# DLRM tower: whole-tile evacuation of the dot products, double-buffered small ids, a lagged startup pipeline and a rescheduled last MLP round

A Trainium2 kernel in raw Bass, reviewed for correctness before it was run.

## The reference

~~~python
import numpy as np
import jax
import jax.numpy as jnp
def _softmax(x, axis=-1):
    return jax.nn.softmax(x, axis=axis)
def _gelu(x):
    return jax.nn.gelu(x, approximate=True)
def _silu(x):
    return jax.nn.silu(x)
def _sigmoid(x):
    return jax.nn.sigmoid(x)
def _layernorm(x, axis=-1, eps=1e-05):
    m = jnp.mean(x, axis=axis, keepdims=True)
    v = jnp.var(x, axis=axis, keepdims=True)
    return (x - m) / jnp.sqrt(v + eps)
def _scatter_add(tgt, idx, src, axis=0):
    return tgt.at[idx].add(src)
def _segment_sum(src, seg, n):
    return jax.ops.segment_sum(src, seg, n)
kernel_name = 'mk_dlrm_tower_d1_rec_r8_15f584'
def setup_inputs(seed: int=0):
    np.random.seed(seed)
    _w = jnp.asarray
    def _rec_inputs():
        import jax
        import jax.numpy as jnp
        _tk = jax.random.key(seed)
        dense_ctx = jax.random.normal(jax.random.fold_in(_tk, 190), (512, 16), jnp.float32)
        ids = jnp.stack([jax.random.randint(jax.random.fold_in(_tk, 200 + f), (512,), 0, v, jnp.int32) for f, v in enumerate([1000, 12500, 1250, 1250, 1250, 1000, 12500, 12500, 1000, 1000, 1250, 1250, 12500, 1000, 1250, 12500, 12500, 1000, 1250, 1000, 12500, 12500, 1000, 1250, 1250, 1000, 1250, 1000, 1000, 1000, 1000, 1250])], axis=1)
        tbl_0 = 0.05 * jax.random.normal(jax.random.fold_in(_tk, 500 + 0), (1000, 256), jnp.float32)
        tbl_1 = 0.05 * jax.random.normal(jax.random.fold_in(_tk, 500 + 1), (12500, 256), jnp.float32)
        tbl_2 = 0.05 * jax.random.normal(jax.random.fold_in(_tk, 500 + 2), (1250, 256), jnp.float32)
        tbl_3 = 0.05 * jax.random.normal(jax.random.fold_in(_tk, 500 + 3), (1250, 256), jnp.float32)
        tbl_4 = 0.05 * jax.random.normal(jax.random.fold_in(_tk, 500 + 4), (1250, 256), jnp.float32)
        tbl_5 = 0.05 * jax.random.normal(jax.random.fold_in(_tk, 500 + 5), (1000, 256), jnp.float32)
        tbl_6 = 0.05 * jax.random.normal(jax.random.fold_in(_tk, 500 + 6), (12500, 256), jnp.float32)
        tbl_7 = 0.05 * jax.random.normal(jax.random.fold_in(_tk, 500 + 7), (12500, 256), jnp.float32)
        tbl_8 = 0.05 * jax.random.normal(jax.random.fold_in(_tk, 500 + 8), (1000, 256), jnp.float32)
        tbl_9 = 0.05 * jax.random.normal(jax.random.fold_in(_tk, 500 + 9), (1000, 256), jnp.float32)
        tbl_10 = 0.05 * jax.random.normal(jax.random.fold_in(_tk, 500 + 10), (1250, 256), jnp.float32)
        tbl_11 = 0.05 * jax.random.normal(jax.random.fold_in(_tk, 500 + 11), (1250, 256), jnp.float32)
        tbl_12 = 0.05 * jax.random.normal(jax.random.fold_in(_tk, 500 + 12), (12500, 256), jnp.float32)
        tbl_13 = 0.05 * jax.random.normal(jax.random.fold_in(_tk, 500 + 13), (1000, 256), jnp.float32)
        tbl_14 = 0.05 * jax.random.normal(jax.random.fold_in(_tk, 500 + 14), (1250, 256), jnp.float32)
        tbl_15 = 0.05 * jax.random.normal(jax.random.fold_in(_tk, 500 + 15), (12500, 256), jnp.float32)
        tbl_16 = 0.05 * jax.random.normal(jax.random.fold_in(_tk, 500 + 16), (12500, 256), jnp.float32)
        tbl_17 = 0.05 * jax.random.normal(jax.random.fold_in(_tk, 500 + 17), (1000, 256), jnp.float32)
        tbl_18 = 0.05 * jax.random.normal(jax.random.fold_in(_tk, 500 + 18), (1250, 256), jnp.float32)
        tbl_19 = 0.05 * jax.random.normal(jax.random.fold_in(_tk, 500 + 19), (1000, 256), jnp.float32)
        tbl_20 = 0.05 * jax.random.normal(jax.random.fold_in(_tk, 500 + 20), (12500, 256), jnp.float32)
        tbl_21 = 0.05 * jax.random.normal(jax.random.fold_in(_tk, 500 + 21), (12500, 256), jnp.float32)
        tbl_22 = 0.05 * jax.random.normal(jax.random.fold_in(_tk, 500 + 22), (1000, 256), jnp.float32)
        tbl_23 = 0.05 * jax.random.normal(jax.random.fold_in(_tk, 500 + 23), (1250, 256), jnp.float32)
        tbl_24 = 0.05 * jax.random.normal(jax.random.fold_in(_tk, 500 + 24), (1250, 256), jnp.float32)
        tbl_25 = 0.05 * jax.random.normal(jax.random.fold_in(_tk, 500 + 25), (1000, 256), jnp.float32)
        tbl_26 = 0.05 * jax.random.normal(jax.random.fold_in(_tk, 500 + 26), (1250, 256), jnp.float32)
        tbl_27 = 0.05 * jax.random.normal(jax.random.fold_in(_tk, 500 + 27), (1000, 256), jnp.float32)
        tbl_28 = 0.05 * jax.random.normal(jax.random.fold_in(_tk, 500 + 28), (1000, 256), jnp.float32)
        tbl_29 = 0.05 * jax.random.normal(jax.random.fold_in(_tk, 500 + 29), (1000, 256), jnp.float32)
        tbl_30 = 0.05 * jax.random.normal(jax.random.fold_in(_tk, 500 + 30), (1000, 256), jnp.float32)
        tbl_31 = 0.05 * jax.random.normal(jax.random.fold_in(_tk, 500 + 31), (1250, 256), jnp.float32)
        _rk = jax.random.fold_in(_tk, 7)
        W_top1 = 0.0441942 * jax.random.normal(jax.random.fold_in(_tk, 801), (512, 512), jnp.float32)
        W_top2 = 0.0441942 * jax.random.normal(jax.random.fold_in(_tk, 802), (512, 256), jnp.float32)
        W_top3 = 0.0625 * jax.random.normal(jax.random.fold_in(_tk, 803), (256, 1), jnp.float32)
        b_top1 = jnp.zeros((512,), jnp.float32)
        b_top2 = jnp.zeros((256,), jnp.float32)
        return (dense_ctx, ids, tbl_0, tbl_1, tbl_2, tbl_3, tbl_4, tbl_5, tbl_6, tbl_7, tbl_8, tbl_9, tbl_10, tbl_11, tbl_12, tbl_13, tbl_14, tbl_15, tbl_16, tbl_17, tbl_18, tbl_19, tbl_20, tbl_21, tbl_22, tbl_23, tbl_24, tbl_25, tbl_26, tbl_27, tbl_28, tbl_29, tbl_30, tbl_31, W_top1, b_top1, W_top2, b_top2, W_top3)
    dense_ctx, ids, tbl_0, tbl_1, tbl_2, tbl_3, tbl_4, tbl_5, tbl_6, tbl_7, tbl_8, tbl_9, tbl_10, tbl_11, tbl_12, tbl_13, tbl_14, tbl_15, tbl_16, tbl_17, tbl_18, tbl_19, tbl_20, tbl_21, tbl_22, tbl_23, tbl_24, tbl_25, tbl_26, tbl_27, tbl_28, tbl_29, tbl_30, tbl_31, W_top1, b_top1, W_top2, b_top2, W_top3 = _rec_inputs()
    def _L0_rec_setup():
        import jax, jax.numpy as jnp
        import numpy as np
        B, N, D = (1024, 32, 256)
        key = jax.random.key(seed)
        x = jax.random.normal(key, (B, N, D), dtype=jnp.float32)
        return {'x': x}
    _L0_rec_all = _L0_rec_setup()
    _L0_rec_in = {k: v for k, v in _L0_rec_all.items() if k in ()}
    del _L0_rec_all
    return {'dense_ctx': dense_ctx, 'ids': ids, 'tbl_0': tbl_0, 'tbl_1': tbl_1, 'tbl_2': tbl_2, 'tbl_3': tbl_3, 'tbl_4': tbl_4, 'tbl_5': tbl_5, 'tbl_6': tbl_6, 'tbl_7': tbl_7, 'tbl_8': tbl_8, 'tbl_9': tbl_9, 'tbl_10': tbl_10, 'tbl_11': tbl_11, 'tbl_12': tbl_12, 'tbl_13': tbl_13, 'tbl_14': tbl_14, 'tbl_15': tbl_15, 'tbl_16': tbl_16, 'tbl_17': tbl_17, 'tbl_18': tbl_18, 'tbl_19': tbl_19, 'tbl_20': tbl_20, 'tbl_21': tbl_21, 'tbl_22': tbl_22, 'tbl_23': tbl_23, 'tbl_24': tbl_24, 'tbl_25': tbl_25, 'tbl_26': tbl_26, 'tbl_27': tbl_27, 'tbl_28': tbl_28, 'tbl_29': tbl_29, 'tbl_30': tbl_30, 'tbl_31': tbl_31, 'W_top1': W_top1, 'b_top1': b_top1, 'W_top2': W_top2, 'b_top2': b_top2, 'W_top3': W_top3}
def reference(dense_ctx, ids, tbl_0, tbl_1, tbl_2, tbl_3, tbl_4, tbl_5, tbl_6, tbl_7, tbl_8, tbl_9, tbl_10, tbl_11, tbl_12, tbl_13, tbl_14, tbl_15, tbl_16, tbl_17, tbl_18, tbl_19, tbl_20, tbl_21, tbl_22, tbl_23, tbl_24, tbl_25, tbl_26, tbl_27, tbl_28, tbl_29, tbl_30, tbl_31, W_top1, b_top1, W_top2, b_top2, W_top3):
    import jax
    import jax.numpy as jnp
    def _L0_rec_ref(x):
        import jax, jax.numpy as jnp
        import numpy as np
        B, N, D = (1024, 32, 256)
        b, n, d = x.shape
        iu, ju = jnp.triu_indices(n, k=1)
        dots = jnp.einsum('bnd,bmd->bnm', x, x)
        return dots[:, iu, ju]
    e = jnp.stack([tbl_0[ids[:, 0]], tbl_1[ids[:, 1]], tbl_2[ids[:, 2]], tbl_3[ids[:, 3]], tbl_4[ids[:, 4]], tbl_5[ids[:, 5]], tbl_6[ids[:, 6]], tbl_7[ids[:, 7]], tbl_8[ids[:, 8]], tbl_9[ids[:, 9]], tbl_10[ids[:, 10]], tbl_11[ids[:, 11]], tbl_12[ids[:, 12]], tbl_13[ids[:, 13]], tbl_14[ids[:, 14]], tbl_15[ids[:, 15]], tbl_16[ids[:, 16]], tbl_17[ids[:, 17]], tbl_18[ids[:, 18]], tbl_19[ids[:, 19]], tbl_20[ids[:, 20]], tbl_21[ids[:, 21]], tbl_22[ids[:, 22]], tbl_23[ids[:, 23]], tbl_24[ids[:, 24]], tbl_25[ids[:, 25]], tbl_26[ids[:, 26]], tbl_27[ids[:, 27]], tbl_28[ids[:, 28]], tbl_29[ids[:, 29]], tbl_30[ids[:, 30]], tbl_31[ids[:, 31]]], axis=1)
    z = _L0_rec_ref(e)
    z = z.reshape(z.shape[0], -1)
    h = jnp.concatenate([z, dense_ctx], axis=1)
    h = jnp.maximum(h @ W_top1 + b_top1, 0.0)
    h = jnp.maximum(h @ W_top2 + b_top2, 0.0)
    y = h @ W_top3
    return y
_drawn_inputs = setup_inputs
def setup_inputs(seed=0):
    import zlib
    import numpy as np
    out = dict(_drawn_inputs(seed))
    spreads = {'b_top1': (0.0, 0.1), 'b_top2': (0.0, 0.1)}
    factors = {}
    for name, (base, spread) in spreads.items():
        noise = np.random.default_rng([zlib.crc32(name.encode()), seed]).standard_normal(out[name].shape)
        drawn = base * np.exp(spread * noise) if base else spread * noise
        out[name] = jnp.asarray(drawn.astype(out[name].dtype))
    for name, factor in factors.items():
        out[name] = (out[name] * factor).astype(out[name].dtype)
    return out
~~~

## The kernel before

This version passed the check below.

~~~python
from contextlib import ExitStack
import numpy as np
import concourse.bass as bass
from concourse import mybir
F32 = mybir.dt.float32
F32R = mybir.dt.float32r
I32 = mybir.dt.int32
ALU = mybir.AluOpType
ACT = mybir.ActivationFunctionType
P = 128
Q = 32
QUADS = P // Q
N_FIELDS = 32
LOOKED_UP = 4
GROUP = P // N_FIELDS
BATCH = 8
HALF = BATCH // 2
SAMPLES = BATCH * GROUP
BLOCK = 128
BATCHES = BLOCK // SAMPLES
UNIT = 2
PER_GATHER = P // SAMPLES
GATHERS = (N_FIELDS - LOOKED_UP) // PER_GATHER
FILLS = (GATHERS + 1) // 2
SLOTS = BATCHES * GATHERS
JJ = N_FIELDS // QUADS
ACT_SAMPLES = 1
FILL_BANKS = [f % 3 for f in range(15)] + [1]
ROUND = {"layer1": [2, 3, 4, 6, 7, 8, 9, 10], "relu1": 11, "layer2": [13, 14], "relu2": 15, "layer3": 15}
LAST_ROUND = {"layer1": [2, 2, 3, 3, 4, 4, 5, 5], "relu1": 6, "layer2": [], "relu2": None, "layer3": None}
AHEAD = 2
RING = 2 * AHEAD
def build_tower(nc, table, ids, small_tables, small_ids, chunk_rows, dense, w1, w1d, b1, w2, b2, w3, out):
    D = table.shape[1]
    DC = D // P
    B = out.shape[1]
    NB = B // BLOCK
    NM = NB * BATCHES
    H1, H2 = w1.shape[2], w2.shape[2]
    N1, N2 = H1 // P, H2 // P
    KR, CHUNKS = chunk_rows.shape
    assert N_FIELDS == Q and GROUP == QUADS and DC == 2 and CHUNKS % 2 == 0
    TWOS = LOOKED_UP * CHUNKS // 2
    assert FILLS == BATCH // 2 == LOOKED_UP and BATCHES == 2 * UNIT and len(FILL_BANKS) == BATCHES * FILLS == TWOS
    with ExitStack() as ctx:
        def sb(name, shape, dt=F32):
            return ctx.enter_context(nc.sbuf_tensor(name, shape, dt))
        def bank(name):
            return ctx.enter_context(nc.psum_tensor(name, [P, 512], F32))
        def sem(name):
            return ctx.enter_context(nc.semaphore(name))
        ids_sb = sb("ids_sb", [P, 2, NM * GATHERS], I32)
        row_ids = sb("row_ids", [P, NM * GATHERS], I32)
        ident = sb("ident", [P, P])
        small_ids_sb = sb("small_ids_sb", [KR, LOOKED_UP, B], I32)
        chunk_rows_sb = sb("chunk_rows_sb", [KR, CHUNKS])
        small_sb = sb("small_sb", [KR, 2, CHUNKS, D])
        high = sb("high", [KR, RING, D], F32R)
        low = sb("low", [KR, RING, D], F32R)
        one_hot = sb("one_hot", [KR, RING, B], F32R)
        kept = sb("kept", [P, DC, B, LOOKED_UP])
        rows = sb("rows", [P, SLOTS, D])
        xt = sb("xt", [P, BATCHES, DC, 2, SAMPLES, N_FIELDS], F32R)
        squares = sb("squares", [P, 2, UNIT * BATCH, N_FIELDS])
        pairs = sb("pairs", [P, NB, JJ, BLOCK])
        dense_sb = sb("dense_sb", [dense.shape[0], B])
        w1d_sb = sb("w1d_sb", [dense.shape[0], H1])
        w1_sb = sb("w1_sb", [P, JJ, H1])
        w2_sb = sb("w2_sb", [P, N1, H2])
        w3_sb = sb("w3_sb", [P, N2])
        b1_sb = sb("b1_sb", [P, N1])
        b2_sb = sb("b2_sb", [P, N2])
        h1 = sb("h1", [P, N1, BLOCK])
        h2 = sb("h2", [P, N2, BLOCK])
        y = sb("y", [1, B])
        xt_ps = [bank(f"xt_ps{n}") for n in range(3)]
        dots_ps = [ctx.enter_context(nc.psum_tensor(f"dots_ps{n}", [P, HALF, 2, P], F32)) for n in range(2)]
        found_ps = [[dots_ps[n][:, c * 2:(c + 1) * 2, :, :].rearrange("p g h s -> p (g h s)") for c in range(DC)]
                    for n in range(2)]
        mlp_ps = bank("mlp_ps")
        loop_ps = [mlp_ps[:, n * BLOCK:(n + 1) * BLOCK] for n in range(N1)]
        last_l1_ps = [ps[:, 0:BLOCK] for ps in (*xt_ps, mlp_ps)]
        last_l2_ps = [ps[:, 0:BLOCK] for ps in found_ps[0]]
        last_l3_ps = found_ps[1][0][0:1, 0:BLOCK]
        ids_in = sem("ids_in")
        small_in = [[sem(f"small_in{k}_{c}") for c in range(0, CHUNKS, 2)] for k in range(LOOKED_UP)]
        small_ids_in = [sem(f"small_ids_in{k}") for k in range(LOOKED_UP)]
        chunk_rows_in = sem("chunk_rows_in")
        weights_in = sem("weights_in")
        biases_in = sem("biases_in")
        ident_zeroed = sem("ident_zeroed")
        ident_set = sem("ident_set")
        ids_ready = sem("ids_ready")
        high_ready = sem("high_ready")
        low_ready = sem("low_ready")
        one_hot_ready = sem("one_hot_ready")
        chunk_used = sem("chunk_used")
        found_kept = sem("found_kept")
        gathered = [sem(f"gathered{n}") for n in range(SLOTS)]
        transposed = sem("transposed")
        a_ready = sem("a_ready")
        b_ready = sem("b_ready")
        kept_a_ready = sem("kept_a_ready")
        kept_b_ready = sem("kept_b_ready")
        dots_done = sem("dots_done")
        aa_taken = sem("aa_taken")
        dots_taken = sem("dots_taken")
        moved_act = sem("moved_act")
        moved_dve = sem("moved_dve")
        l1_done = sem("l1_done")
        h1_ready = sem("h1_ready")
        l2_done = sem("l2_done")
        h2_ready = sem("h2_ready")
        l3_done = sem("l3_done")
        y_ready = sem("y_ready")
        stored = sem("stored")
        def earlier(b, n, by):
            return (b, n - by) if n >= by else (b - 1, n - by + BATCHES)
        def before_first(b):
            return isinstance(b, int) and b < 0
        def is_first(b):
            return isinstance(b, int) and b == 0
        def xt_fill(n, part, u):
            fields = min(2, GATHERS - 2 * u) * PER_GATHER
            at = 2 * PER_GATHER * u
            return xt[:, n, :, part, :, at:at + fields].rearrange("d c s f -> d c f s"), fields
        def fill_ps(n, u, fields):
            ps = xt_ps[FILL_BANKS[n * FILLS + u]][:]
            return ps.rearrange("d (c f s) -> d c f s", c=DC, s=SAMPLES)[:, :, 0:fields, :]
        def square(n, h, s, product):
            at = (n % UNIT) * BATCH + h * HALF
            return (squares[Q * s:Q * (s + 1), n // UNIT, at:at + HALF, :],
                    dots_ps[h][Q * s:Q * (s + 1), :, product, Q * s:Q * (s + 1)])
        def unit_to_move(b, n, u):
            if u == 0:
                b, n = earlier(b, n, 1)
            return (b if n == 3 else b - 1, 1 - n // 2, (u - 1) % FILLS) if n % UNIT and not before_first(b if n == 3 else b - 1) else None
        def moves(b, unit, of, part, parts):
            todo = []
            for s in (range(ACT_SAMPLES), range(ACT_SAMPLES, GROUP))[of]:
                for q in range(QUADS):
                    col = s * Q + unit * UNIT * BATCH
                    to = pairs[Q * q:Q * (q + 1), b, :, col:col + UNIT * BATCH]
                    todo.append((to, squares[Q * s:Q * (s + 1), unit, :, JJ * q:JJ * (q + 1)].rearrange("i g j -> i j g")))
            return todo[part * len(todo) // parts:(part + 1) * len(todo) // parts]
        block = ctx.enter_context(nc.Block())
        @block.sync
        def _(sp):
            sp.dma_start(ids_sb[:], ids).then_inc(ids_in, 16)
            for k in range(LOOKED_UP):
                if k:
                    sp.dma_start(small_ids_sb[:, k, :],
                                 small_ids[:, k, :].to_broadcast([KR, B])).then_inc(small_ids_in[k], 16)
                if k >= 2:
                    sp.wait_ge(high_ready, (k - 1) * CHUNKS // 2)
                    sp.wait_ge(low_ready, (k - 1) * CHUNKS // 2)
                for c in range(0, CHUNKS, 2):
                    sp.dma_start(small_sb[:, k % 2, c:c + 2, :],
                                 small_tables[k][:, c:c + 2, :]).then_inc(small_in[k][c // 2], 16)
            for to, source in ((b1_sb, b1), (b2_sb, b2), (w3_sb, w3)):
                sp.dma_start(to[:], source).then_inc(biases_in, 16)
            for j in range(JJ):
                sp.dma_start(w1_sb[:, j, :], w1[:, j, :]).then_inc(weights_in, 16)
            sp.dma_start(w1d_sb[:], w1d).then_inc(weights_in, 16)
            sp.dma_start(w2_sb[:], w2).then_inc(weights_in, 16)
            sp.dma_start(dense_sb[:], dense).then_inc(weights_in, 16)
            sp.wait_ge(y_ready, NB)
            sp.dma_start(out, y[:]).then_inc(stored, 16)
            sp.wait_ge(stored, 16)
        @block.gpsimd
        def _(pool):
            nc.gpsimd.memset(ident[:], 0.0).then_inc(ident_zeroed, 1)
            pool.wait_ge(ident_zeroed, 1)
            nc.gpsimd.affine_select(out=ident[:], in_=ident[:], compare_op=ALU.not_equal, fill=1.0, base=0,
                                    pattern=[[-1, P]], channel_multiplier=1).then_inc(ident_set, 1)
            pool.wait_ge(ids_ready, 1)
            for m in range(NM):
                for t in range(GATHERS):
                    slot = m % BATCHES * GATHERS + t
                    if m >= BATCHES and t % 2 == 0:
                        pool.wait_ge(transposed, (m - BATCHES) * FILLS + t // 2 + 1)
                    nc.gpsimd.indirect_dma_start(
                        rows[:, slot, :], None, table,
                        bass.IndirectOffsetOnAxis(ap=row_ids[:, m * GATHERS + t:m * GATHERS + t + 1], axis=0)).then_inc(gathered[slot], 16)
        @block.vector
        def _(dve):
            dve.wait_ge(ids_in, 16)
            nc.vector.tensor_tensor(row_ids[:], ids_sb[:, 0, :], ids_sb[:, 1, :], ALU.add).then_inc(ids_ready, 1)
            def take_b(b, n, u):
                dve.wait_ge(a_ready, b * BATCHES * FILLS + (n * FILLS + u + 1))
                to, fields = xt_fill(n, 1, u)
                nc.vector.tensor_tensor(to, fill_ps(n, u, fields), xt_fill(n, 0, u)[0],
                                        ALU.subtract).then_inc(b_ready, 1)
            def take_kept_b(b, n):
                dve.wait_ge(kept_a_ready, b * BATCHES + (n + 1))
                nc.vector.tensor_tensor(xt[:, n, :, 1, :, N_FIELDS - LOOKED_UP:],
                                        kept[:, :, bass.ds((b * BATCHES + n) * SAMPLES, SAMPLES), :],
                                        xt[:, n, :, 0, :, N_FIELDS - LOOKED_UP:],
                                        ALU.subtract).then_inc(kept_b_ready, 1)
            def take_dots(b, n, h):
                dve.wait_ge(aa_taken, b * BATCHES * 2 + (2 * n + h + 1))
                for s in range(GROUP):
                    to, ab = square(n, h, s, 1)
                    last = nc.vector.tensor_tensor(to, ab, to, ALU.add)
                last.then_inc(dots_taken, 1)
            def move(b, unit, part):
                if part == 0:
                    dve.wait_ge(dots_taken, b * BATCHES * 2 + (unit + 1) * UNIT * 2)
                for to, source in moves(b, unit, 1, part, FILLS):
                    last = nc.vector.tensor_copy(to, source)
                if part == FILLS - 1:
                    last.then_inc(moved_dve, 1)
            def step(b, n):
                for u in range(FILLS):
                    take_b(b, n, u)
                    if u == 0 and not before_first(earlier(b, n, 2)[0]):
                        take_dots(*earlier(b, n, 2), 1)
                    if u == 2:
                        take_dots(*earlier(b, n, 1), 0)
                    if u == 3:
                        take_kept_b(b, n)
                    if unit_to_move(b, n, u):
                        move(*unit_to_move(b, n, u))
            def prepare(two):
                for i in range(2 * two, 2 * two + 2):
                    k, c = divmod(i, CHUNKS)
                    if c == 0:
                        dve.wait_ge(small_ids_in[k], 16)
                    if i >= RING:
                        dve.wait_ge(chunk_used, i - RING + 1)
                    nc.vector.tensor_scalar(one_hot[:, i % RING, :], small_ids_sb[:, k, :], chunk_rows_sb[:, c:c + 1],
                                            None, ALU.is_equal).then_inc(one_hot_ready, 1)
                dve.wait_ge(high_ready, two + 1)
                at = (i - 1) % RING
                nc.vector.tensor_tensor(low[:, at:at + 2, :], small_sb[:, k % 2, c - 1:c + 1, :],
                                        high[:, at:at + 2, :], ALU.subtract).then_inc(low_ready, 1)
            dve.wait_ge(chunk_rows_in, 16)
            for two in range(AHEAD):
                prepare(two)
            for two in range(TWOS):
                take_b(0, *divmod(two, FILLS))
                if two + AHEAD < TWOS:
                    prepare(two + AHEAD)
            for n in range(BATCHES):
                take_kept_b(0, n)
            for h in range(4):
                take_dots(0, h // 2, h % 2)
            for part in range(FILLS - 1):
                move(0, 0, part)
            take_dots(0, 2, 0)
            for n in range(2):
                step(1, n)
            with dve.Fori(1, NB - 1) as b:
                for n in range(2, BATCHES + 2):
                    step(b + n // BATCHES, n % BATCHES)
            step(NB - 1, 2)
            step(NB - 1, 3)
            move(NB - 1, 0, FILLS - 1)
            take_dots(NB - 1, BATCHES - 2, 1)
            take_dots(NB - 1, BATCHES - 1, 0)
            take_dots(NB - 1, BATCHES - 1, 1)
            for part in range(FILLS):
                move(NB - 1, 1, part)
        @block.scalar
        def _(act):
            act.dma_start(small_ids_sb[:, 0, :], small_ids[:, 0, :].to_broadcast([KR, B])).then_inc(small_ids_in[0], 16)
            act.dma_start(chunk_rows_sb[:], chunk_rows).then_inc(chunk_rows_in, 16)
            def keep_found(k):
                act.wait_ge(chunk_used, (k + 1) * CHUNKS)
                for c in range(DC):
                    last = nc.scalar.copy(kept[:, c, :, k], found_ps[k % 2][c])
                last.then_inc(found_kept, 1)
            def take_a(b, n, u):
                act.wait_ge(transposed, b * BATCHES * FILLS + (n * FILLS + u + 1))
                to, fields = xt_fill(n, 0, u)
                nc.scalar.copy(to, fill_ps(n, u, fields)).then_inc(a_ready, 1)
            def take_aa(b, n, h):
                act.wait_ge(dots_done, b * BATCHES * 2 + (2 * n + h + 1))
                if h == 0 and n % UNIT == 0 and not is_first(b):
                    act.wait_ge(moved_dve, 2 * b + (n // UNIT - 1))
                for s in range(GROUP):
                    to, aa = square(n, h, s, 0)
                    last = nc.scalar.mul(to, aa, 0.5)
                last.then_inc(aa_taken, 1)
            def take_kept_a(b, n):
                nc.scalar.copy(xt[:, n, :, 0, :, N_FIELDS - LOOKED_UP:],
                               kept[:, :, bass.ds((b * BATCHES + n) * SAMPLES, SAMPLES), :]
                               ).then_inc(kept_a_ready, 1)
            def move(b, unit, part):
                if part == 1:
                    act.wait_ge(dots_taken, b * BATCHES * 2 + (unit + 1) * UNIT * 2)
                for to, source in moves(b, unit, 0, part - 1, FILLS - 1) if part else ():
                    last = nc.scalar.copy(to, source)
                if part == FILLS - 1:
                    last.then_inc(moved_act, 1)
            def relu1(banks, n):
                nc.scalar.activation(h1[:, n, :], banks[n], ACT.Relu, bias=b1_sb[:, n:n + 1]).then_inc(h1_ready, 1)
            def relu2(b, banks):
                act.wait_ge(l2_done, b + 1)
                for n in range(N2):
                    nc.scalar.activation(h2[:, n, :], banks[n], ACT.Relu, bias=b2_sb[:, n:n + 1]).then_inc(h2_ready, 1)
            def keep_y(b, ps):
                act.wait_ge(l3_done, b + 1)
                nc.scalar.copy(y[:, bass.ds(b * BLOCK, BLOCK)], ps).then_inc(y_ready, 1)
            def prepare(two):
                i = 2 * two
                k, c = divmod(i, CHUNKS)
                if i >= RING:
                    act.wait_ge(chunk_used, i + 2 - RING)
                act.wait_ge(small_in[k][c // 2], 16)
                nc.scalar.copy(high[:, i % RING:i % RING + 2, :],
                               small_sb[:, k % 2, c:c + 2, :]).then_inc(high_ready, 1)
            for two in range(AHEAD):
                prepare(two)
            for two in range(TWOS):
                if two % (CHUNKS // 2) == 0 and two:
                    keep_found(2 * two // CHUNKS - 1)
                take_a(0, *divmod(two, FILLS))
                if two + AHEAD < TWOS:
                    prepare(two + AHEAD)
            keep_found(LOOKED_UP - 1)
            act.wait_ge(found_kept, LOOKED_UP)
            for n in range(BATCHES):
                take_kept_a(0, n)
            act.wait_ge(biases_in, 48)
            def mlp(b, at, schedule):
                if at == schedule["relu1"]:
                    act.wait_ge(l1_done, N1 * (b + 1))
                    for k in range(N1):
                        relu1(loop_ps, k)
                if at == schedule["relu2"]:
                    relu2(b, loop_ps)
                    keep_y(b, loop_ps[0][0:1, :])
            def step(b, n, mlp_block=None, at=0, schedule=None):
                for u in range(FILLS):
                    take_a(b, n, u)
                    if u == 0 and not before_first(earlier(b, n, 2)[0]):
                        take_aa(*earlier(b, n, 2), 1)
                    if u == 2:
                        take_aa(*earlier(b, n, 1), 0)
                    if u == 1:
                        take_kept_a(b, n)
                    if schedule:
                        mlp(mlp_block, at + u, schedule)
                    if unit_to_move(b, n, u):
                        move(*unit_to_move(b, n, u))
            for h in range(4):
                take_aa(0, h // 2, h % 2)
            for part in range(FILLS - 1):
                move(0, 0, part)
            take_aa(0, 2, 0)
            for n in range(2):
                step(1, n)
            with act.Fori(1, NB - 1) as b:
                for n in range(BATCHES):
                    step(b + (n + 2) // BATCHES, (n + 2) % BATCHES, b - 1, n * FILLS, ROUND)
            for n in range(2):
                step(NB - 1, n + 2, NB - 2, n * FILLS, LAST_ROUND)
            move(NB - 1, 0, FILLS - 1)
            take_aa(NB - 1, BATCHES - 2, 1)
            take_aa(NB - 1, BATCHES - 1, 0)
            take_aa(NB - 1, BATCHES - 1, 1)
            for part in range(FILLS):
                move(NB - 1, 1, part)
            relu2(NB - 2, loop_ps)
            keep_y(NB - 2, loop_ps[0][0:1, :])
            for k in range(N1):
                act.wait_ge(l1_done, (NB - 1) * N1 + k + 1)
                relu1(last_l1_ps, k)
            relu2(NB - 1, last_l2_ps)
            keep_y(NB - 1, last_l3_ps)
        @block.tensor
        def _(pe):
            def look_up(two):
                for i in range(2 * two, 2 * two + 2):
                    k, c = divmod(i, CHUNKS)
                    if c == 0 and k >= 2:
                        pe.wait_ge(found_kept, k - 1)
                    pe.wait_ge(one_hot_ready, i + 1)
                    if i % 2 == 0:
                        pe.wait_ge(high_ready, two + 1)
                        pe.wait_ge(low_ready, two + 1)
                    for part in (high, low):
                        for d in range(DC):
                            last = nc.tensor.matmul(
                                found_ps[k % 2][d], part[:, i % RING, d * P:(d + 1) * P], one_hot[:, i % RING, :],
                                start=(c == 0 and part is high), stop=(c == CHUNKS - 1 and part is low))
                    last.then_inc(chunk_used, 1)
            def fill(b, n, u):
                at_fill = n * FILLS + u
                ps = xt_ps[FILL_BANKS[at_fill]]
                if not (is_first(b) and at_fill < 3):
                    last_use = max(f - (f >= at_fill) * len(FILL_BANKS) for f in range(len(FILL_BANKS))
                                   if FILL_BANKS[f] == FILL_BANKS[at_fill])
                    pe.wait_ge(b_ready, b * BATCHES * FILLS + (last_use + 1))
                for t in range(2 * u, min(2 * u + 2, GATHERS)):
                    slot = n * GATHERS + t
                    pe.wait_ge(gathered[slot], 16 * (b + 1))
                    for c in range(DC):
                        at = (2 * c + t % 2) * P
                        last = nc.tensor.transpose(ps[:, at:at + P],
                                                   rows[:, slot, c * P:(c + 1) * P], ident[:])
                last.then_inc(transposed, 1)
            def dots(b, n, u):
                h = u // 2
                if u == 0:
                    pe.wait_ge(b_ready, b * BATCHES * FILLS + (n + 1) * FILLS)
                    pe.wait_ge(kept_b_ready, b * BATCHES + (n + 1))
                if u % 2 == 0 and not (is_first(b) and n == 0):
                    pe.wait_ge(dots_taken, b * BATCHES * 2 + (2 * n + h - 1))
                for g in range(2 * u, 2 * u + 2):
                    for c in range(DC):
                        x = xt[:, n, c, :, g * GROUP:(g + 1) * GROUP, :].rearrange("d h s f -> d h (s f)")
                        last = nc.tensor.matmul(dots_ps[h][:, g % HALF, :, :], x[:, 0, :], x,
                                                start=(c == 0), stop=(c == DC - 1))
                if u % 2 == 1:
                    last.then_inc(dots_done, 1)
            def layer1(b, n, half, banks):
                for j in range(half * JJ // 2, (half + 1) * JJ // 2):
                    nc.tensor.matmul(banks[n], w1_sb[:, j, n * P:(n + 1) * P], pairs[:, b, j, :],
                                     start=(j == 0), stop=False)
                if half:
                    nc.tensor.matmul(banks[n], w1d_sb[:, n * P:(n + 1) * P], dense_sb[:, bass.ds(b * BLOCK, BLOCK)],
                                     start=False, stop=True).then_inc(l1_done, 1)
            def layer2(n, k, banks):
                done = nc.tensor.matmul(banks[n], w2_sb[:, k, n * P:(n + 1) * P], h1[:, k, :],
                                        start=(k == 0), stop=(k == N1 - 1))
                if n == N2 - 1 and k == N1 - 1:
                    done.then_inc(l2_done, 1)
            def pairs_complete(b):
                pe.wait_ge(moved_dve, 2 * (b + 1))
                pe.wait_ge(moved_act, 2 * (b + 1))
            def layer3(b, ps):
                for k in range(N2):
                    pe.wait_ge(h2_ready, N2 * b + (k + 1))
                    last = nc.tensor.matmul(ps, w3_sb[:, k:k + 1], h2[:, k, :], start=(k == 0), stop=(k == N2 - 1))
                last.then_inc(l3_done, 1)
            def mlp(b, at, schedule):
                for i, when in enumerate(schedule["layer1"]):
                    if at == when:
                        if i == 0:
                            pairs_complete(b)
                            pe.wait_ge(a_ready, ((b + 1) * BATCHES + 2) * FILLS + 1)
                        layer1(b, i // 2, i % 2, loop_ps)
                for i, when in enumerate(schedule["layer2"]):
                    if at == when:
                        if i == 0:
                            pe.wait_ge(h1_ready, N1 * (b + 1))
                        for k in range(N1):
                            layer2(i, k, loop_ps)
                if at == schedule["layer3"]:
                    pe.wait_ge(h2_ready, N2 * (b + 1))
                    layer3(b, loop_ps[0][0:1, :])
            def step(b, n, mlp_block=None, at=0, schedule=None):
                for u in range(FILLS):
                    fill(b, n, u)
                    if u:
                        dots(*earlier(b, n, 1), u - 1)
                    elif not before_first(earlier(b, n, 2)[0]):
                        dots(*earlier(b, n, 2), FILLS - 1)
                    if schedule:
                        mlp(mlp_block, at + u, schedule)
            pe.wait_ge(ident_set, 1)
            for two in range(TWOS):
                look_up(two)
                fill(0, *divmod(two, FILLS))
            pe.wait_ge(found_kept, LOOKED_UP)
            for two in range(3 * FILLS - 1):
                dots(0, *divmod(two, FILLS))
            for n in range(2):
                step(1, n)
            pe.wait_ge(weights_in, 16 * (JJ + 3))
            with pe.Fori(1, NB - 1) as b:
                for n in range(BATCHES):
                    step(b + (n + 2) // BATCHES, (n + 2) % BATCHES, b - 1, n * FILLS, ROUND)
            for n in range(2):
                step(NB - 1, n + 2, NB - 2, n * FILLS, LAST_ROUND)
            dots(NB - 1, BATCHES - 2, FILLS - 1)
            for u in range(FILLS):
                dots(NB - 1, BATCHES - 1, u)
            pe.wait_ge(h1_ready, N1 * (NB - 1))
            for n in range(N2):
                for k in range(N1):
                    layer2(n, k, loop_ps)
            pe.wait_ge(h2_ready, N2 * (NB - 1))
            layer3(NB - 2, loop_ps[0][0:1, :])
            pairs_complete(NB - 1)
            for k in range(N1 + 1):
                if k < N1:
                    if last_l1_ps[k] is last_l1_ps[-1]:
                        pe.wait_ge(y_ready, NB - 1)
                    for half in range(2):
                        layer1(NB - 1, k, half, last_l1_ps)
                if k:
                    pe.wait_ge(h1_ready, (NB - 1) * N1 + k)
                    for n in range(N2):
                        layer2(n, k - 1, last_l2_ps)
            layer3(NB - 1, last_l3_ps)
def kernel(**inputs):
    import concourse.bacc as bacc
    from concourse.bass_utils import run_bass_kernel_spmd
    a = {k: np.asarray(v) for k, v in inputs.items()}
    ids, dense = a["ids"], a["dense_ctx"]
    B, F = ids.shape
    nb, nm = B // BLOCK, B // SAMPLES
    tables = [a[f"tbl_{f}"] for f in range(F)]
    by_size = sorted(range(F), key=lambda f: -tables[f].shape[0])
    order = sorted(by_size[:F - LOOKED_UP]) + sorted(by_size[F - LOOKED_UP:])
    gathered, looked_up = order[:F - LOOKED_UP], order[F - LOOKED_UP:]
    samples = np.arange(B).reshape(nb, GROUP, B // nb // GROUP).transpose(0, 2, 1).reshape(nm, SAMPLES)
    ids_m = ids[samples]
    per_gather = ids_m[:, :, gathered].reshape(nm, SAMPLES, GATHERS, PER_GATHER).transpose(3, 1, 0, 2)
    first_row = np.cumsum([0] + [tables[f].shape[0] for f in gathered[:-1]]).astype(np.int32)
    base = np.repeat(first_row.reshape(GATHERS, PER_GATHER).T, SAMPLES, axis=0)
    chunks = 8
    n_rows = tables[looked_up[0]].shape[0]
    kr = n_rows // chunks
    assert kr <= P and kr * chunks == n_rows and all(tables[f].shape[0] == n_rows for f in looked_up)
    W1 = a["W_top1"]
    H1 = W1.shape[1]
    row_of = np.zeros((F, F), np.int64)
    iu, ju = np.triu_indices(F, k=1)
    row_of[iu, ju] = row_of[ju, iu] = np.arange(len(iu))
    i, j = np.nonzero(1 - np.eye(F, dtype=np.int64))
    w1 = np.zeros((QUADS, Q, JJ, H1), W1.dtype)
    w1[j // JJ, i, j % JJ] = W1[row_of[np.array(order)[i], np.array(order)[j]]]
    arrays = {
        "table": np.concatenate([tables[f] for f in gathered], axis=0),
        "ids": np.stack([per_gather.reshape(P, -1), np.tile(base, (1, nm))], axis=1),
        "small_tables": np.stack([tables[f].reshape(kr, chunks, -1) for f in looked_up]),
        "small_ids": ids_m[:, :, looked_up].reshape(B, LOOKED_UP).T[None],
        "chunk_rows": np.arange(n_rows, dtype=np.float32).reshape(kr, chunks),
        "dense": dense.T,
        "w1": w1.reshape(P, JJ, H1),
        "w1d": W1[len(iu):],
        "b1": a["b_top1"].reshape(-1, P).T,
        "w2": a["W_top2"].reshape(H1 // P, P, -1).transpose(1, 0, 2),
        "b2": a["b_top2"].reshape(-1, P).T,
        "w3": a["W_top3"].reshape(-1, P).T,
    }
    arrays = {k: np.ascontiguousarray(v) for k, v in arrays.items()}
    nc = bacc.Bacc("TRN2", target_bir_lowering=False, num_devices=1)
    args = [nc.dram_tensor(k, v.shape, mybir.dt.from_np(v.dtype), kind="ExternalInput").ap() for k, v in arrays.items()]
    args.append(nc.dram_tensor("out", (1, B), F32, kind="ExternalOutput").ap())
    build_tower(nc, *args)
    got = run_bass_kernel_spmd(nc, [arrays], core_ids=[0]).results[0]["out"]
    return got.reshape(B, 1)
~~~

## The change

The change evacuates each half batch of dot products with one ScalarE multiply and one VectorE add over all 128 partitions, into a wider `summed` buffer whose diagonal blocks the moves then pick out. To pay for that buffer, `small_ids_sb` shrinks to two slots that are reloaded field by field. During startup the transposed fills trail the table look-ups by `LAG` steps, and the fills of block 1 interleave with the dot products of block 0. In the last round, layer 1 is spread over more steps and its relu runs after the loop steps, so the engines stall less.

~~~diff
--- before.py
+++ after.py
@@ -26,10 +26,11 @@
 JJ = N_FIELDS // QUADS
 ACT_SAMPLES = 1
 FILL_BANKS = [f % 3 for f in range(15)] + [1]
 ROUND = {"layer1": [2, 3, 4, 6, 7, 8, 9, 10], "relu1": 11, "layer2": [13, 14], "relu2": 15, "layer3": 15}
-LAST_ROUND = {"layer1": [2, 2, 3, 3, 4, 4, 5, 5], "relu1": 6, "layer2": [], "relu2": None, "layer3": None}
+LAST_ROUND = {"layer1": [1, 2, 3, 4, 5, 6, 7, 7], "relu1": None, "layer2": [], "relu2": None, "layer3": None}
 AHEAD = 2
+LAG = 2
 RING = 2 * AHEAD
 def build_tower(nc, table, ids, small_tables, small_ids, chunk_rows, dense, w1, w1d, b1, w2, b2, w3, out):
     D = table.shape[1]
     DC = D // P
@@ -51,18 +52,18 @@
             return ctx.enter_context(nc.semaphore(name))
         ids_sb = sb("ids_sb", [P, 2, NM * GATHERS], I32)
         row_ids = sb("row_ids", [P, NM * GATHERS], I32)
         ident = sb("ident", [P, P])
-        small_ids_sb = sb("small_ids_sb", [KR, LOOKED_UP, B], I32)
+        small_ids_sb = sb("small_ids_sb", [KR, 2, B], I32)
         chunk_rows_sb = sb("chunk_rows_sb", [KR, CHUNKS])
         small_sb = sb("small_sb", [KR, 2, CHUNKS, D])
         high = sb("high", [KR, RING, D], F32R)
         low = sb("low", [KR, RING, D], F32R)
         one_hot = sb("one_hot", [KR, RING, B], F32R)
         kept = sb("kept", [P, DC, B, LOOKED_UP])
         rows = sb("rows", [P, SLOTS, D])
         xt = sb("xt", [P, BATCHES, DC, 2, SAMPLES, N_FIELDS], F32R)
-        squares = sb("squares", [P, 2, UNIT * BATCH, N_FIELDS])
+        summed = sb("summed", [P, 2, UNIT * BATCH, P])
         pairs = sb("pairs", [P, NB, JJ, BLOCK])
         dense_sb = sb("dense_sb", [dense.shape[0], B])
         w1d_sb = sb("w1d_sb", [dense.shape[0], H1])
         w1_sb = sb("w1_sb", [P, JJ, H1])
@@ -126,12 +127,11 @@
             return xt[:, n, :, part, :, at:at + fields].rearrange("d c s f -> d c f s"), fields
         def fill_ps(n, u, fields):
             ps = xt_ps[FILL_BANKS[n * FILLS + u]][:]
             return ps.rearrange("d (c f s) -> d c f s", c=DC, s=SAMPLES)[:, :, 0:fields, :]
-        def square(n, h, s, product):
+        def half(n, h, product):
             at = (n % UNIT) * BATCH + h * HALF
-            return (squares[Q * s:Q * (s + 1), n // UNIT, at:at + HALF, :],
-                    dots_ps[h][Q * s:Q * (s + 1), :, product, Q * s:Q * (s + 1)])
+            return summed[:, n // UNIT, at:at + HALF, :], dots_ps[h][:, :, product, :]
         def unit_to_move(b, n, u):
             if u == 0:
                 b, n = earlier(b, n, 1)
             return (b if n == 3 else b - 1, 1 - n // 2, (u - 1) % FILLS) if n % UNIT and not before_first(b if n == 3 else b - 1) else None
@@ -140,21 +140,23 @@
             for s in (range(ACT_SAMPLES), range(ACT_SAMPLES, GROUP))[of]:
                 for q in range(QUADS):
                     col = s * Q + unit * UNIT * BATCH
                     to = pairs[Q * q:Q * (q + 1), b, :, col:col + UNIT * BATCH]
-                    todo.append((to, squares[Q * s:Q * (s + 1), unit, :, JJ * q:JJ * (q + 1)].rearrange("i g j -> i j g")))
+                    square = summed[Q * s:Q * (s + 1), unit, :, Q * s + JJ * q:Q * s + JJ * (q + 1)]
+                    todo.append((to, square.rearrange("i g j -> i j g")))
             return todo[part * len(todo) // parts:(part + 1) * len(todo) // parts]
         block = ctx.enter_context(nc.Block())
         @block.sync
         def _(sp):
             sp.dma_start(ids_sb[:], ids).then_inc(ids_in, 16)
             for k in range(LOOKED_UP):
-                if k:
-                    sp.dma_start(small_ids_sb[:, k, :],
-                                 small_ids[:, k, :].to_broadcast([KR, B])).then_inc(small_ids_in[k], 16)
                 if k >= 2:
+                    sp.wait_ge(one_hot_ready, (k - 1) * CHUNKS)
                     sp.wait_ge(high_ready, (k - 1) * CHUNKS // 2)
                     sp.wait_ge(low_ready, (k - 1) * CHUNKS // 2)
+                if k:
+                    sp.dma_start(small_ids_sb[:, k % 2, :],
+                                 small_ids[:, k, :].to_broadcast([KR, B])).then_inc(small_ids_in[k], 16)
                 for c in range(0, CHUNKS, 2):
                     sp.dma_start(small_sb[:, k % 2, c:c + 2, :],
                                  small_tables[k][:, c:c + 2, :]).then_inc(small_in[k][c // 2], 16)
             for to, source in ((b1_sb, b1), (b2_sb, b2), (w3_sb, w3)):
@@ -198,12 +200,10 @@
                                         xt[:, n, :, 0, :, N_FIELDS - LOOKED_UP:],
                                         ALU.subtract).then_inc(kept_b_ready, 1)
             def take_dots(b, n, h):
                 dve.wait_ge(aa_taken, b * BATCHES * 2 + (2 * n + h + 1))
-                for s in range(GROUP):
-                    to, ab = square(n, h, s, 1)
-                    last = nc.vector.tensor_tensor(to, ab, to, ALU.add)
-                last.then_inc(dots_taken, 1)
+                to, ab = half(n, h, 1)
+                nc.vector.tensor_tensor(to, ab, to, ALU.add).then_inc(dots_taken, 1)
             def move(b, unit, part):
                 if part == 0:
                     dve.wait_ge(dots_taken, b * BATCHES * 2 + (unit + 1) * UNIT * 2)
                 for to, source in moves(b, unit, 1, part, FILLS):
@@ -227,30 +227,37 @@
                     if c == 0:
                         dve.wait_ge(small_ids_in[k], 16)
                     if i >= RING:
                         dve.wait_ge(chunk_used, i - RING + 1)
-                    nc.vector.tensor_scalar(one_hot[:, i % RING, :], small_ids_sb[:, k, :], chunk_rows_sb[:, c:c + 1],
+                    nc.vector.tensor_scalar(one_hot[:, i % RING, :], small_ids_sb[:, k % 2, :], chunk_rows_sb[:, c:c + 1],
                                             None, ALU.is_equal).then_inc(one_hot_ready, 1)
                 dve.wait_ge(high_ready, two + 1)
                 at = (i - 1) % RING
                 nc.vector.tensor_tensor(low[:, at:at + 2, :], small_sb[:, k % 2, c - 1:c + 1, :],
                                         high[:, at:at + 2, :], ALU.subtract).then_inc(low_ready, 1)
             dve.wait_ge(chunk_rows_in, 16)
             for two in range(AHEAD):
                 prepare(two)
-            for two in range(TWOS):
-                take_b(0, *divmod(two, FILLS))
+            for two in range(TWOS + LAG):
                 if two + AHEAD < TWOS:
                     prepare(two + AHEAD)
-            for n in range(BATCHES):
+                if two == TWOS:
+                    take_kept_b(0, 0)
+                if two >= LAG:
+                    take_b(0, *divmod(two - LAG, FILLS))
+            for n in range(1, BATCHES):
                 take_kept_b(0, n)
-            for h in range(4):
-                take_dots(0, h // 2, h % 2)
-            for part in range(FILLS - 1):
-                move(0, 0, part)
-            take_dots(0, 2, 0)
-            for n in range(2):
-                step(1, n)
+            take_dots(0, 0, 0)
+            take_dots(0, 0, 1)
+            for u in range(FILLS):
+                take_b(1, 0, u)
+                take_dots(0, 1 + u // 2, u % 2)
+                if u:
+                    move(0, 0, u - 1)
+            take_kept_b(1, 0)
+            take_dots(0, 3, 0)
+            move(0, 0, FILLS - 1)
+            step(1, 1)
             with dve.Fori(1, NB - 1) as b:
                 for n in range(2, BATCHES + 2):
                     step(b + n // BATCHES, n % BATCHES)
             step(NB - 1, 2)
@@ -277,12 +284,11 @@
             def take_aa(b, n, h):
                 act.wait_ge(dots_done, b * BATCHES * 2 + (2 * n + h + 1))
                 if h == 0 and n % UNIT == 0 and not is_first(b):
                     act.wait_ge(moved_dve, 2 * b + (n // UNIT - 1))
-                for s in range(GROUP):
-                    to, aa = square(n, h, s, 0)
-                    last = nc.scalar.mul(to, aa, 0.5)
-                last.then_inc(aa_taken, 1)
+                    act.wait_ge(moved_act, 2 * b + (n // UNIT - 1))
+                to, aa = half(n, h, 0)
+                nc.scalar.mul(to, aa, 0.5).then_inc(aa_taken, 1)
             def take_kept_a(b, n):
                 nc.scalar.copy(xt[:, n, :, 0, :, N_FIELDS - LOOKED_UP:],
                                kept[:, :, bass.ds((b * BATCHES + n) * SAMPLES, SAMPLES), :]
                                ).then_inc(kept_a_ready, 1)
@@ -311,24 +317,28 @@
                 nc.scalar.copy(high[:, i % RING:i % RING + 2, :],
                                small_sb[:, k % 2, c:c + 2, :]).then_inc(high_ready, 1)
             for two in range(AHEAD):
                 prepare(two)
-            for two in range(TWOS):
+            for two in range(TWOS + LAG):
                 if two % (CHUNKS // 2) == 0 and two:
                     keep_found(2 * two // CHUNKS - 1)
-                take_a(0, *divmod(two, FILLS))
+                if two == TWOS:
+                    act.wait_ge(found_kept, LOOKED_UP)
+                    take_kept_a(0, 0)
                 if two + AHEAD < TWOS:
                     prepare(two + AHEAD)
-            keep_found(LOOKED_UP - 1)
-            act.wait_ge(found_kept, LOOKED_UP)
-            for n in range(BATCHES):
+                if two >= LAG:
+                    take_a(0, *divmod(two - LAG, FILLS))
+            for n in range(1, BATCHES):
                 take_kept_a(0, n)
             act.wait_ge(biases_in, 48)
+            def relu1_all(b):
+                act.wait_ge(l1_done, N1 * (b + 1))
+                for k in range(N1):
+                    relu1(loop_ps, k)
             def mlp(b, at, schedule):
                 if at == schedule["relu1"]:
-                    act.wait_ge(l1_done, N1 * (b + 1))
-                    for k in range(N1):
-                        relu1(loop_ps, k)
+                    relu1_all(b)
                 if at == schedule["relu2"]:
                     relu2(b, loop_ps)
                     keep_y(b, loop_ps[0][0:1, :])
             def step(b, n, mlp_block=None, at=0, schedule=None):
@@ -343,22 +353,27 @@
                     if schedule:
                         mlp(mlp_block, at + u, schedule)
                     if unit_to_move(b, n, u):
                         move(*unit_to_move(b, n, u))
-            for h in range(4):
-                take_aa(0, h // 2, h % 2)
-            for part in range(FILLS - 1):
-                move(0, 0, part)
-            take_aa(0, 2, 0)
-            for n in range(2):
-                step(1, n)
+            take_aa(0, 0, 0)
+            take_aa(0, 0, 1)
+            for u in range(FILLS):
+                take_a(1, 0, u)
+                take_aa(0, 1 + u // 2, u % 2)
+                if u:
+                    move(0, 0, u - 1)
+            take_kept_a(1, 0)
+            take_aa(0, 3, 0)
+            move(0, 0, FILLS - 1)
+            step(1, 1)
             with act.Fori(1, NB - 1) as b:
                 for n in range(BATCHES):
                     step(b + (n + 2) // BATCHES, (n + 2) % BATCHES, b - 1, n * FILLS, ROUND)
             for n in range(2):
                 step(NB - 1, n + 2, NB - 2, n * FILLS, LAST_ROUND)
             move(NB - 1, 0, FILLS - 1)
             take_aa(NB - 1, BATCHES - 2, 1)
+            relu1_all(NB - 2)
             take_aa(NB - 1, BATCHES - 1, 0)
             take_aa(NB - 1, BATCHES - 1, 1)
             for part in range(FILLS):
                 move(NB - 1, 1, part)
@@ -460,16 +475,23 @@
                         dots(*earlier(b, n, 2), FILLS - 1)
                     if schedule:
                         mlp(mlp_block, at + u, schedule)
             pe.wait_ge(ident_set, 1)
-            for two in range(TWOS):
-                look_up(two)
-                fill(0, *divmod(two, FILLS))
+            for two in range(TWOS + LAG):
+                if two < TWOS:
+                    look_up(two)
+                if two >= LAG:
+                    fill(0, *divmod(two - LAG, FILLS))
             pe.wait_ge(found_kept, LOOKED_UP)
-            for two in range(3 * FILLS - 1):
-                dots(0, *divmod(two, FILLS))
-            for n in range(2):
-                step(1, n)
+            for u in range(FILLS):
+                dots(0, 0, u)
+            for u in range(FILLS):
+                fill(1, 0, u)
+                dots(0, 1 + u // 2, 2 * (u % 2))
+                dots(0, 1 + u // 2, 2 * (u % 2) + 1)
+            for u in range(FILLS - 1):
+                dots(0, 3, u)
+            step(1, 1)
             pe.wait_ge(weights_in, 16 * (JJ + 3))
             with pe.Fori(1, NB - 1) as b:
                 for n in range(BATCHES):
                     step(b + (n + 2) // BATCHES, (n + 2) % BATCHES, b - 1, n * FILLS, ROUND)
~~~

## The check

The check is the build for the chip, then a run in the instruction-level simulator with its race detector on. The run must end, and the outputs must be finite and agree with the reference within bounds. The ways it can end:

A. it passes
B. a data race: two accesses to the same memory (SBUF, PSUM or DRAM) that nothing orders, a PSUM bank conflict among them
C. a semaphore race: a wait that different increments can meet, or an increment or clear that is not ordered with a wait and can change what the wait sees
D. deadlock or hang: instructions wait on each other for ever, whether the build finds the cycle, the simulator stops, or the run times out
E. NaN or inf turns up in an output or on the way
F. wrong values: finite, but they differ from the reference by more than the check allows
G. a read of memory that was never written or still holds another tile's data, or an access out of bounds
H. the build refuses the kernel: no space, an operand or instruction that the hardware rules do not allow, or a check of the builder such as low-precision accumulation
I. the chip stops the program with an error

## The review, before the run

**SBUF space.** `summed` is 2·16·128·4 = 16384 bytes per partition, where `squares` was 4096. `small_ids_sb` falls from 8192 to 4096. All tensors now sum to 211840 bytes per partition. The Trainium skill's page "SBUF — State Buffer" gives about 208 KiB usable, which is 212992 bytes. It fits with about 1.1 KiB to spare. This deserves the least trust, since padding or hidden constants eat into that margin.

**`small_ids_sb` reuse.** SP reloads slot `k % 2` after `sp.wait_ge(one_hot_ready, (k - 1) * CHUNKS)`. For k=2 that is 8, all of field 0; for k=3 it is 16. VectorE reaches 8 in `prepare(3)`, which needs no field-2 data, so there is no cycle. `small_sb` keeps its `high_ready` and `low_ready` waits.

**`summed`.**
- ScalarE writes, VectorE adds in place after `aa_taken`, and both engines' moves wait on `dots_taken`.
- Reuse by the next block needs move number 2b−1 for n=0 and 2b for n=2. These are exactly the values waited for on `moved_dve` and `moved_act`.
- The new self-wait cannot hang. `move(b-1,0,3)` precedes `step(b,1)`, where `take_aa(b,0,0)` sits. `move(b-1,1,3)` is in `step(b,2)`, before `take_aa(b,2,0)` in `step(b,3)`.
- Off-diagonal blocks hold finite products of different samples. The matmul writes all of `dots_ps[h]`, so nothing is uninitialised.
- `Q * s + JJ * q` selects the same values as before, with shapes 32×8×16 on both sides.

**Lagged startup.** At iteration t, PE runs `look_up(t)` then `fill(t-2)`.
- `look_up(t)` needs `prepare(t)`, issued by both engines at iteration t−2.
- `prepare(t+2)` needs `chunk_used` 2t+2, which `look_up(t)` supplies.
- `fill(f)` needs `b_ready` f−2 (14 for f=15, bank 1), supplied by earlier `take_b` calls.
- `keep_found(3)` at t=16 needs 32 chunks, complete after `look_up(15)`.
- PE waits for `found_kept` 4 before `dots`, which reuses the `found_ps` banks.

**Block 0 to block 1.**
- `dots_taken` order stays (0,0,0) to (0,3,0). `dots(0,1,0)` waits for 1, `dots(0,2,0)` for 3, `dots(0,3,0)` for 5, `dots(0,3,2)` for 6. Each is reachable before any fill it could block.
- `fill(1,0,0..3)` waits for `b_ready` 13, 16, 15 and 17. The last comes from `take_b(1,0,0)`, earlier on VectorE.
- `take_a(1,0,u)` overwrites `xt[:,0]` only after ScalarE has seen `dots_done` 2, so `dots(0,0,*)` has finished reading.
- `move(0,0,0)` follows the fourth `take_dots`, as its wait of 4 requires.
- The new sequence ends where `step(1,0)` ended. PE leaves `dots(0,3,3)` and both other engines leave half 1 of batch 3 to `step(1,1)`.

**Last round.**
- Layer 1 now starts at step 1. `pairs_complete(2)` needs 6 moves from each engine; the sixth is in `step(3,2)` at u=0. It depends on `dots(3,0,3)`, which PE issued at u=0.
- `a_ready` 57 is `take_a(3,2,0)`, after `keep_y(1)`, so `mlp_ps` is free.
- The groups run as [1,2], [3,4], [5,6], [7,7], and each closes before the next `start`, as sharing one bank requires.
- `relu1_all(NB - 2)` waits for `l1_done` 12, reached at PE step 7. The preceding `take_aa(3,2,1)` needs only `dots(3,2,3)`, which waits on nothing later in ScalarE.
- PE's next write to `mlp_ps` waits for `h1_ready` 12.

**Banks.** ScalarE and VectorE read one `dots_ps[h]` in turn through `aa_taken`, and PE rewrites it after `dots_taken`. The other half is in other banks.

**Python scope.** The function `half` is shadowed only inside the tensor block, which never calls it. No use of `squares` or the old `square()` remains.

**Numerics.** The same products, halving and addition reach `pairs`; accuracy is unchanged.

Chances: A 90, B 3, C 1, D 2, E 0.5, F 1, G 0.5, H 2, I 0.

Forecast: A

## The result

The version passed the check.

## An earlier try

An earlier version of this change failed with a data race:

~~~text
RaceCondition: Single-core race (core 0)
WRITE(summed) without proper synchronization with prior op READ(summed) which is Activation instruction #61, but this WRITE is only synchronized with Activation instructions through #60.
Prior Instruction I-1221 : ACT TensorCopy out=[dt.float32@pairs_set+262144:[[4096, 32], [128, 8], [1, 16]]] in=[dt.float32@summed_set+16:[[4096, 32], [1, 8], [128, 16]]] 
Current Instruction I-1234 : ACT Activation wait:S[moved_dve]>=1 out=[dt.float32@summed_set:[[4096, 128], [1, 512]]] in=[dt.float32@dots_ps0_set:[[1024, 128], [256, 4], [1, 128]], 0, 0.5, 0] func=ActivationFunctionType.Identity  update:S[aa_taken]++1
~~~

From that version to this one:

~~~diff
--- before.py
+++ after.py
@@ -285,6 +285,7 @@
                 act.wait_ge(dots_done, b * BATCHES * 2 + (2 * n + h + 1))
                 if h == 0 and n % UNIT == 0 and not is_first(b):
                     act.wait_ge(moved_dve, 2 * b + (n // UNIT - 1))
+                    act.wait_ge(moved_act, 2 * b + (n // UNIT - 1))
                 to, aa = half(n, h, 0)
                 nc.scalar.mul(to, aa, 0.5).then_inc(aa_taken, 1)
             def take_kept_a(b, n):
~~~

## Why

The place that decides is the reuse of `summed`. ScalarE's `move` reads it, and a later `take_aa` on the same engine overwrites it. The earlier try failed there and differs from the passing version only by `act.wait_ge(moved_act, 2 * b + (n // UNIT - 1))`.

**The two instructions.**
- The reported read starts at `summed_set+16` and writes `pairs_set+262144`. A `pairs` row is 4·8·128 = 4096 elements, so the target is partition 64 of block 0. That is s=0, q=2 of unit 0, the first copy of `move(0, 0, FILLS - 1)`.
- The reported write waits `moved_dve]>=1` and reads `dots_ps0`, so it is `take_aa(1, 0, 0)`.
- ScalarE first issues two DMA starts, 16 `prepare` copies, 8 `keep_found` copies, 16 `take_a` and 4 `take_kept_a`, partly interleaved, 46 in all. The new startup block follows.
- Counted from one, `take_aa(0, 3, 0)` is 60 and the q=2 copy is 61. This fits the message; the tool does not state its numbering.

**Why the old order was safe without the wait.** In the version before, `move(0,0,3)` ran in `step(1, 0)` at u=0, ahead of `take_a(1, 0, 1..3)`. `dots(1,0,*)` wait for `b_ready` 20, which needs `take_a(1,0,3)`. So `dots_done` told ScalarE that the move had ended.

**Why the new order needs it.** The last move part now follows all four `take_a(1, 0, u)` and `take_aa(0, 3, 0)`.
- `dots(1,0,0)` waits for `b_ready` 20, `kept_b_ready` 5 and `dots_taken` 7. All of these stem from ScalarE work before the move.
- `moved_dve` 1 follows VectorE's `take_dots(0, 3, 0)`, by which VectorE had seen nothing from ScalarE later than the `aa_taken` of `take_aa(0, 3, 0)`. This matches "through #60".
- `moved_act` is raised by the last copy of the move, and `take_aa(1,0,0)` waits for 1.
- The wait cannot hang, because the move comes earlier in ScalarE's program.

On later trips the move again precedes the last three of the four `take_a` calls that feed the dots, so `dots_done` also covers it. A version with the wait at that one trip only was not run.

**VectorE on `summed`.** Its in-place add waits for `aa_taken`. That follows ScalarE's `moved_dve` wait, so VectorE's own earlier reads are ordered by the round trip.

**`small_ids_sb`.** SP now issues the reload after `sp.wait_ge(one_hot_ready, (k - 1) * CHUNKS)`, 8 for field 2. Leaving that DMA ahead of the waits, as in the old code, would let it overwrite slot 0 while the compares read it (not run).

**Space.** The tensors sum to 211840 bytes per partition. With four id slots the sum would be 215936, above 212992 (not run).

**Last round.** Layer 1 groups [1,2], [3,4], [5,6], [7,7] close one before the next starts in `mlp_ps`. Interleaving them in that bank could lose partial sums (not run). `relu1_all(NB - 2)` waits for `l1_done` 12, which PE raises without any later ScalarE work.

The pass does not show how close the values lie to the bound, nor which of the other waits are needed.

## On a chip

No chip run is shown, so the pass leaves open whether the remaining orderings hold under real timing. The Trainium skill's page "VectorE: DVE Perf Modes" measures stale reads between consecutive instructions of one engine with no semaphore, but for read-after-write. Whether the earlier try's write-after-read on ScalarE would corrupt data on silicon is shown by nothing here.

## The review in hindsight

The forecast was right. The deciding step was the `summed` bullet, which counted the reuse as needing "move number 2b−1 for n=0 and 2b for n=2" and matched it to "exactly the values waited for on `moved_dve` and `moved_act`". That closes the one place where the earlier try failed. Its startup counts, such as `b_ready` 13, 16, 15 and 17 and the `dots_taken` values 1, 3, 5 and 6, agree with the code on a recount, as does the sum of 211840 bytes.

There is one real gap. The review checked the added ScalarE self-wait for its value and for a hang, but did not ask why it is there now when the version before had none. Asking that shows that `move(0, 0, FILLS - 1)` slid behind `take_a(1, 0, 3)` and lost its path through `dots_done`. The earlier try failed at that trip, not over SBUF space.

## What to carry to other kernels

When work is reordered on one engine, list the orderings that existed only because another engine's semaphore happened to follow that work, and check each one again. Do not count on program order alone to order a later write after an earlier read by the same engine; the race detector refused exactly that here. If the indirect path is gone, wait on the engine's own completion semaphore, and check that its increment comes earlier in that engine's program. Start-up code written out by hand needs this check separately from the loop.
